# A change to a kernel

A Trainium2 kernel in raw Bass. Each change is traced through the code before it is run; then its result is given, and at the end why.

## The inputs

From the reference program:

~~~python
kernel_name = 'mk_adaln_d1_jaxref_r8_2d4b5d'
~~~

The reference program's inputs, by name, type and shape:

~~~text
L0_attn_hidden_states: float32 [4, 1024, 256]
L0_attn_w_qkv: float32 [768, 256]
L0_attn_b_qkv: float32 [768]
L0_attn_w_out: float32 [256, 256]
L0_attn_b_out: float32 [256]
L0_ffn_down_w: float32 [256, 128]
L0_ffn_down_b: float32 [128]
L0_ffn_up_w: float32 [128, 256]
L0_ffn_up_b: float32 [256]
L0_ffn_router_w: float32 [256, 8]
L0_ffn_router_b: float32 [8]
L0_ffn_shared_w1: float32 [128, 128]
L0_ffn_shared_b1: float32 [128]
L0_ffn_shared_w2: float32 [128, 128]
L0_ffn_shared_b2: float32 [128]
L0_ffn_core_w: float32 [256, 256]
L0_ffn_core_b: float32 [256]
L0_ffn_e0_w1: float32 [128, 128]
L0_ffn_e0_b1: float32 [128]
L0_ffn_e0_w2: float32 [128, 128]
L0_ffn_e0_b2: float32 [128]
L0_ffn_e1_w1: float32 [128, 256]
L0_ffn_e1_b1: float32 [256]
L0_ffn_e1_w2: float32 [256, 128]
L0_ffn_e1_b2: float32 [128]
L0_ffn_e2_w1: float32 [128, 384]
L0_ffn_e2_b1: float32 [384]
L0_ffn_e2_w2: float32 [384, 128]
L0_ffn_e2_b2: float32 [128]
L0_ffn_e3_w1: float32 [128, 512]
L0_ffn_e3_b1: float32 [512]
L0_ffn_e3_w2: float32 [512, 128]
L0_ffn_e3_b2: float32 [128]
L0_ffn_e4_w1: float32 [128, 128]
L0_ffn_e4_b1: float32 [128]
L0_ffn_e4_w2: float32 [128, 128]
L0_ffn_e4_b2: float32 [128]
L0_ffn_e5_w1: float32 [128, 256]
L0_ffn_e5_b1: float32 [256]
L0_ffn_e5_w2: float32 [256, 128]
L0_ffn_e5_b2: float32 [128]
L0_ffn_e6_w1: float32 [128, 384]
L0_ffn_e6_b1: float32 [384]
L0_ffn_e6_w2: float32 [384, 128]
L0_ffn_e6_b2: float32 [128]
L0_ffn_e7_w1: float32 [128, 512]
L0_ffn_e7_b1: float32 [512]
L0_ffn_e7_w2: float32 [512, 128]
L0_ffn_e7_b2: float32 [128]
L0_c: float32 [4, 256]
L0_wmod: float32 [256, 1536]
~~~

## The kernel

This version passes the check below. Parts that the changes do not touch are left out, as marked.

~~~python
import concourse.bass as bass
from concourse import mybir
from contextlib import ExitStack
B, S, D, L = 4, 1024, 256, 128
P = 128
DC = D // P
TB = S // P
CH = 512
HB = S // CH
NCH = B * HB
TC = CH // P
HID = [128, 256, 384, 512, 128, 256, 384, 512]
E = len(HID)
# ... lines 14 to 27 left out
AX = mybir.AxisListType.X
class Chain:
# ... lines 30 to 35 left out
    def link(self, ins):
        self.eng.wait_ge(self.sem, self.mark(ins))
    def hold(self, ins, idle):
        hold(self.eng, self.sem, self.mark(ins), idle)
def hold(eng, sem, value, idle):
    eng.wait_ge(sem, value)
    eng.sem_inc(idle, 1)
# ... lines 43 to 52 left out
def adaln_block(nc, a, out):
    ctx = ExitStack()
    attn = ExitStack()
    K = Kept()
    K.hf_dram = nc.dram_tensor("hf_dram", (NCH, P, DC, CH), fp32, kind="Internal").ap()
    K.gates_dram = nc.dram_tensor("gates_dram", (NCH, TC, E, P), fp32, kind="Internal").ap()
    K.rows_dram = nc.dram_tensor("rows_dram", (B, 4, D), fp32, kind="Internal").ap()
    with ctx, attn:
        def keep(name, shape, dt=fp32, c=ctx):
            return c.enter_context(nc.sbuf_tensor(name, shape, dt))
        K.sems = lambda *names: [ctx.enter_context(nc.semaphore(n)) for n in names]
        K.idle = {}
        for e in ("dve", "pool", "pe", "sp"):
            K.idle[e], = K.sems("idle_" + e)
        K.x_all = keep("x_all", [P, B * TB, D])
        K.w1h = keep("w1h", [P, NU, P], fp32r)
        K.w1l = keep("w1l", [P, NU, P], fp32r)
        K.w2h = keep("w2h", [P, NU, L], fp32r)
        K.w2l = keep("w2l", [P, NU, L], fp32r)
        K.downh = keep("downh", [P, DC, L], fp32r)
        K.downl = keep("downl", [P, DC, L], fp32r)
        K.coreh = keep("coreh", [P, DC, D], fp32r)
        K.corel = keep("corel", [P, DC, D], fp32r)
        K.uph = keep("uph", [P, D], fp32r)
        K.upl = keep("upl", [P, D], fp32r)
        K.b1c = keep("b1c", [P, NU])
        K.a0c = keep("a0c", [P, NU])
        K.b2c = keep("b2c", [P, GROUPS])
        K.u0 = keep("u0", [P, E, L])
        K.downbc = keep("downbc", [P, 1])
        K.ident = keep("ident", [P, P])
        K.ones2 = keep("ones2", [P, 2])
        K.g0h = keep("g0h", [P, CH], fp32r)
        K.g0l = keep("g0l", [P, CH], fp32r)
        K.negc = keep("negc", [P, E])
        K.cb = keep("cb", [P, GROUPS])
        K.call = keep("call", [P, 1])
        K.rb_bc = keep("rb_bc", [P, E])
        K.iota8 = keep("iota8", [P, E])
        K.lt = keep("lt", [P, TB, 2 * E])
        K.lo8 = K.lt[:, :, 0:E]
        K.m8 = keep("m8", [P, TB, E])
        K.ix = keep("ix", [P, TB, E], u32)
        K.ixf = keep("ixf", [P, TB, 2])
        K.d8 = keep("d8", [P, TB, E])
        K.e8 = K.d8
        K.ssum = keep("ssum", [P, TB])
        K.dp = keep("dp", [P, TB])
        K.g0 = keep("g0", [P, TB])
        K.g1 = keep("g1", [P, TB])
        K.k0 = keep("k0", [P, TB, E])
        K.k1 = K.m8
        K.gates = K.k0
        K.gt = keep("gt", [TB * E, P])
        K.Ah = keep("Ah", [P, DC, D], fp32r, attn)
        K.Al = keep("Al", [P, DC, D], fp32r, attn)
        K.Mh = keep("Mh", [P, DC, D], fp32r, attn)
        K.Ml = keep("Ml", [P, DC, D], fp32r, attn)
        K.bqk = keep("bqk", [P, DC], fp32, attn)
        K.xhat = keep("xhat", [P, TB, D], fp32, attn)
        K.halfneg = keep("halfneg", [P, TB], fp32, attn)
        K.norm = {}
# ... lines 115 to 118 left out
        K.modc = keep("modc", [P, B, 4, DC], fp32, attn)
        K.rwp = keep("rwp", [P, DC, P], fp32r, attn)
        K.rwh = keep("rwh", [P, DC, P], fp32r, attn)
        (K.b1_in, K.x0_in, K.x_in, K.rows_stored, K.xvar_ready, K.xrstd_ready, K.xshift_ready, K.xhat_ready,
         K.lt_read, K.d_ready, K.e_ready, K.gates_ready, K.gt_ps, K.gt_made, K.gt_stored,
         K.h_split, K.dn_ps, K.gf_ready, K.g_ready, K.c_ps, K.c_made) = K.sems(
            "b1_in", "x0_in", "x_in", "rows_stored", "xvar_ready", "xrstd_ready", "xshift_ready", "xhat_ready",
            "lt_read", "d_ready", "e_ready", "gates_ready", "gt_ps", "gt_made", "gt_stored",
            "h_split", "dn_ps", "gf_ready", "g_ready", "c_ps", "c_made")
# ... lines 128 to 131 left out
def aggregate(v, dc, n, lo, hi, sem):
# ... lines 133 to 135 left out
    v.tensor_scalar(n.ve[:, lo:hi], n.mv[:, lo:hi, 1], LN_EPS, None, ALU.add).then_inc(sem, 1)
def shift(v, n, lo, hi, sem):
    v.scalar_tensor_tensor(n.nmr[:, lo:hi], n.mv[:, lo:hi, 0], -1.0, n.rstd[:, lo:hi], ALU.mult, ALU.mult).then_inc(sem, 1)
def normalise(nc, n, dst, t, src, sem):
    nc.scalar.activation(dst, src, ACT.Identity, scale=n.rstd[:, t:t + 1], bias=n.nmr[:, t:t + 1]).then_inc(sem, 1)
def route(v, dve, dc, K, f, part):
    every = [P, TB, E]
    if part == 0:
        dve.wait_ge(K.lt_read, f + 2)
        dc.link(v.tensor_tensor(K.lo8, K.lt[:, :, 0:E], K.lt[:, :, E:2 * E], ALU.add))
        dc.hold(v.tensor_tensor(K.lo8, K.lo8, K.rb_bc[:].unsqueeze(1).to_broadcast(every), ALU.add), K.idle["dve"])
# ... lines 147 to 154 left out
    elif part == 1:
        dve.wait_ge(K.e_ready, f * 2 + 1)
        dc.link(v.reduce_sum(K.ssum[:], K.e8[:], AX))
        dc.link(v.reciprocal(K.ssum[:], K.ssum[:]))
        dc.link(v.tensor_tensor(K.dp[:], K.e8[:, :, 1], K.e8[:, :, 0], ALU.subtract))
        v.tensor_tensor(K.dp[:], K.dp[:], K.ssum[:], ALU.mult).then_inc(K.d_ready, 1)
# ... lines 161 to 163 left out
    else:
        dve.wait_ge(K.e_ready, f * 2 + 2)
        dc.link(v.tensor_scalar(K.g0[:], K.g1[:], 1.0, None, ALU.add))
        dc.link(v.reciprocal(K.g0[:], K.g0[:]))
        dc.link(v.tensor_tensor(K.g1[:], K.g1[:], K.g0[:], ALU.mult))
        v.tensor_tensor(K.k0[:], K.k0[:], K.g0[:].unsqueeze(2).to_broadcast(every), ALU.mult)
        dc.link(v.tensor_tensor(K.k1[:], K.k1[:], K.g1[:].unsqueeze(2).to_broadcast(every), ALU.mult))
        v.tensor_tensor(K.gates[:], K.k0[:], K.k1[:], ALU.add).then_inc(K.gates_ready, 1)
# ... lines 172 to 175 left out
def turn_gates(nc, pe, K, f, dst):
    hold(pe, K.gates_ready, f + 1, K.idle["pe"])
# ... lines 178 to 186 left out
def prepare(nc, a, K):
    setup = ExitStack()
    with setup:
# ... lines 190 to 217 left out
        with nc.Block() as block:
            @block.sync
            def _(sp):
                wm = a["wmod"].rearrange("(c p) n -> p c n", p=P)
                sp.dma_start(wqkv[:], a["w_qkv"].rearrange("(c p) i -> p c i", p=P)).then_inc(wq_in, 16)
                sp.dma_start(wmod[:, :, 0:3 * D], wm[:, :, 0:3 * D]).then_inc(wmodA_in, 16)
                sp.dma_start(K.x_all[:, 0:TB, :], a["x"][0].rearrange("(p t) d -> p t d", t=TB)).then_inc(K.x0_in, 16)
                sp.dma_start(wmod[:, :, 3 * D:6 * D], wm[:, :, 3 * D:6 * D]).then_inc(wmodB_in, 16)
                for b in range(1, B):
                    sp.dma_start(K.x_all[:, b * TB:(b + 1) * TB, :],
                                 a["x"][b].rearrange("(p t) d -> p t d", t=TB)).then_inc(K.x_in, 16)
                sp.wait_ge(grow_made, 1)
                sp.dma_start(K.rows_dram, grow[:]).then_inc(K.rows_stored, 16)
# ... lines 231 to 250 left out
            def _(act):
# ... lines 252 to 261 left out
                act.dma_start(K.b2c[:, 0:1], a["shared_b2"].rearrange("(p n) -> p n", n=1)).then_inc(K.b1_in, 16)
                act.dma_start(K.downbc[:], a["down_b"].rearrange("(p n) -> p n", n=1)).then_inc(K.b1_in, 16)
                for e in range(E):
                    n, u = HID[e] // P, FIRST_UNIT[e + 1]
                    act.dma_start(K.b1c[:, u:u + n], a[f"e{e}_b1"].rearrange("(p n) -> p n", n=n)).then_inc(K.b1_in, 16)
                    act.dma_start(K.b2c[:, e + 1:e + 2], a[f"e{e}_b2"].rearrange("(p n) -> p n", n=1)).then_inc(K.b1_in, 16)
# ... lines 268 to 271 left out
            def _(dve):
# ... lines 273 to 277 left out
                dc.link(v.tensor_scalar(sig[:], sig[:], 1.0, None, ALU.add))
                dc.link(v.reciprocal(sig[:], sig[:]))
                v.tensor_tensor(sc[:], crow[:], sig[:], ALU.mult).then_inc(sc_made, 1)
# ... lines 281 to 301 left out
                def columns_read(n, sem):
                    dve.wait_ge(sem, 1)
                    for w in (0, 1):
                        for k in range(DC):
                            src = bank[n][:, (w * DC + k) * B:(w * DC + k + 1) * B]
                            v.tensor_scalar(K.modc[:, :, 2 * n + w, k], src, float(w), None, ALU.add)
                columns_read(0, modA_ps)
                dve.wait_ge(brow_ps, 1)
                v.tensor_tensor(bvo_bc[:], bank[7][:, 0:D], bo_bc[:], ALU.add)
# ... lines 311 to 314 left out
                for e, h in enumerate(HID):
                    v.tensor_scalar(K.rb_bc[:, e:e + 1], rbraw[:, e:e + 1], -COST_LAMBDA * (2 * L * h), None, ALU.add)
# ... lines 317 to 319 left out
                v.tensor_scalar(s, src, 0.0, 2.0, ALU.is_ge, ALU.mult)
                dc.link(v.tensor_scalar(g, src, -1.0, 0.25, ALU.mult, ALU.max))
                dc.link(v.tensor_tensor(g, src, g, ALU.max))
                dc.link(v.tensor_scalar(s, s, -1.0, None, ALU.add))
                dc.link(v.tensor_tensor(g, g, s, ALU.mult))
                v.tensor_tensor(grow[:, 3, :], grow[:, 0, :], bvo_bc[0:B, :], ALU.mult)
                dve.wait_ge(rows_in, 32)
                dc.link(v.tensor_tensor(grow[:, 2, :], upb[:], coreb[:], ALU.add))
                v.tensor_tensor(grow[:, 2, :], grow[:, 2, :], grow[:, 1, :], ALU.mult).then_inc(grow_made, 1)
# ... lines 329 to 380 left out
def attention(nc, a, K, attn):
# ... lines 382 to 412 left out
    ob = [psc.enter_context(nc.psum_tensor(f"ob{k}", [P, 512], fp32)) for k in range(2)]
# ... lines 414 to 417 left out
    c_bank = ob[1][:, D:D + 2 * E].rearrange("p (e two) -> p e two", two=2)[:, :, 0]
# ... lines 419 to 464 left out
    with nc.Block() as block:
        @block.sync
        def _(sp):
            sp.wait_ge(K.rows_stored, 16)
            sp.dma_start(gv_bc[:], K.rows_dram[:, 3, :].partition_broadcast(P)).then_inc(gv_in, 16)
            sp.dma_start(ga_bc[:], K.rows_dram[:, 0, :].partition_broadcast(P)).then_inc(ga_in, 16)
            for k, piece in enumerate(pieces):
                if k >= 2:
                    sp.wait_ge(w_taken, k - 1)
                sp.dma_start(staged(k), piece[0]).then_inc(w_in[k % 2], 16)
            sp.wait_ge(stored[0], (B - 1) * 16)
            sp.wait_ge(pt_ready, B * TB - 1)
            sp.dma_start(first_h, K.hf_dram[0]).then_inc(first_h_in, 16)
        @block.gpsimd
        def _(pool):
            g = nc.gpsimd
            pc = Chain(pool, p_s)
            def split_piece(k):
# ... lines 483 to 487 left out
                if scale != 1.0:
                    pc.link(g.tensor_scalar(wtmp[:].unsqueeze(1), raw, scale, 0.0, ALU.mult, ALU.add))
                    raw = wtmp[:].unsqueeze(1)
                pc.link(g.tensor_scalar(hi, raw, 1.0, 0.0, ALU.mult, ALU.add))
                pc.link(g.tensor_tensor(lo, raw, hi.bitcast(fp32), ALU.subtract))
                if expert is not None:
                    for j in range(shape[0]):
                        u = FIRST_UNIT[expert + 1] + j
                        pc.link(g.tensor_scalar(wtmp[:], raw[:, j, :], K.a0c[:, u:u + 1], 0.0, ALU.mult, ALU.add))
                        pc.link(g.tensor_tensor(K.u0[:, expert, :], K.u0[:, expert, :], wtmp[:], ALU.add))
# ... lines 498 to 504 left out
            for b in range(B):
                pool.wait_ge(xhat_ready, (b + 1) * TB)
                rows = x_all[:, b * TB:(b + 1) * TB, :]
                g.tensor_tensor(rows, rows, gv_bc[:, b:b + 1, :].to_broadcast([P, TB, D]), ALU.add).then_inc(xp_ready, 1)
# ... lines 509 to 515 left out
        def _(dve):
            v = nc.vector
            idle = K.idle["dve"]
# ... lines 519 to 534 left out
            def row_max(b, t):
                dve.wait_ge(sc_ready, b * TB + t + 1)
                dc.link(v.reduce_max(mx[:, t:t + 1], sc[:, t % 2, :], AX))
                v.tensor_scalar(negm[:, t:t + 1], mx[:, t:t + 1], -SCORE_SCALE, None, ALU.mult).then_inc(negm_ready, 1)
            def residual(b, t, gates_too):
# ... lines 540 to 543 left out
                dc.link(v.scalar_tensor_tensor(ot[:], ob[t % 2][:, 0:D], rinv[:, t:t + 1],
                                               ga_bc[:, bass.ds(b, 1), :].rearrange("p a d -> p (a d)"), ALU.mult, ALU.mult))
                v.tensor_tensor(row(b * TB + t), ot[:], row(b * TB + t), ALU.add).then_inc(x1_ready, 1)
            def stats1(b, t):
                hold(dve, x1_ready, b * TB + t + 1, idle)
                return v.bn_stats(norm["F"].stat[:, t, :], row(b * TB + t))
            def queries_low(p, n):
                half, c = n // 2, n % 2
                cols = slice(half * CH, (half + 1) * CH)
                dve.wait_ge(qh_ready, p * 4 + n + 1)
                v.scalar_tensor_tensor(ql[:, c, cols], quad[n], bqk[:, c:c + 1], qh[:, c, cols].bitcast(fp32),
                                       ALU.add, ALU.subtract).then_inc(ql_ready, 1)
            def values_low(p, n):
                dve.wait_ge(vh_ready, p * 4 + n + 1)
                pair = slice(2 * n, 2 * n + 2)
                v.tensor_tensor(vl[:, pair, :].rearrange("p t d -> p (t d)"), vbank[n],
                                vh[:, pair, :].rearrange("p t d -> p (t d)").bitcast(fp32), ALU.subtract).then_inc(vl_ready, 1)
            def take_logits(f):
                dve.wait_ge(lt_ready, (f + 1) * HB)
                v.tensor_copy(K.lt[:].rearrange("p t e -> p (t e)"), ob[0][:, 0:TB * 2 * E]).then_inc(lt_read, 1)
            def tiles(b, routed, more):
                nP, nF = norm["P"], norm["F"]
                for t in range(TB):
                    dve.wait_ge(pth_ready, b * TB + t + 1)
                    v.tensor_tensor(pTl[:].rearrange("p t q -> p (t q)"), ptp[:],
                                    pTh[:].rearrange("p t q -> p (t q)").bitcast(fp32), ALU.subtract).then_inc(ptl_ready, 1)
                    if t + 2 < TB:
                        row_max(b, t + 2)
                    if more and t >= TB - 2:
                        split_keys(b + 1, t - TB + 2)
                    if more and t == TB - 1:
                        queries_low(b + 1, 0)
                        queries_low(b + 1, 1)
                    if not more and t == TB - 1:
                        split_ffn(b, 0)
                    if t >= 2:
                        stats1(b, t - 2)
                    if t == 1:
                        dve.wait_ge(xp_ready, b + 1)
                    if t:
                        residual(b, t - 1, routed and t - 1 == GATES_TILE)
                    if routed and t < 3:
                        route(v, dve, dc, K, b - 1, t)
                    if more and t < 4:
                        for k in (2 * t, 2 * t + 1):
                            last = v.bn_stats(nP.stat[:, k, :], row((b + 1) * TB + k))
                        if t == 3:
                            dc.hold(last, idle)
                            aggregate(v, dc, nP, 0, TB, xvar_ready)
                    if t == 4:
                        v.tensor_copy(cur[:, 1].unsqueeze(1), modc[:, bass.ds(b, 1), 2:4, :]).then_inc(cur_ready, 1)
                        if more:
                            v.tensor_copy(cur[:, 0].unsqueeze(1), modc[:, bass.ds(b + 1, 1), 0:2, :]).then_inc(cur_ready, 1)
                            dve.wait_ge(xrstd_ready, b + 2)
                            shift(v, nP, 0, TB, xshift_ready)
                    if t == 5:
                        hold(dve, x1_ready, b * TB + 5, idle)
                        aggregate(v, dc, nF, 0, TC, fvar_ready)
                    if t == 6:
                        dve.wait_ge(frstd_ready, 2 * b + 1)
                        shift(v, nF, 0, TC, fshift_ready)
                stats1(b, TB - 2)
            def boundary(f, has_last, has_next):
                p, nP, nF = f + 1, norm["P"], norm["F"]
                if not has_last:
                    v.tensor_copy(cur[:, 0], modc[:, 0, 0:2, :]).then_inc(cur_ready, 1)
                    split_keys(p, 0)
                    split_keys(p, 1)
                    queries_low(p, 0)
                    queries_low(p, 1)
                if has_last:
                    residual(f, TB - 1, False)
                    dc.hold(stats1(f, TB - 1), idle)
                    aggregate(v, dc, nF, TC, TB, fvar_ready)
                if has_next:
                    queries_low(p, 2)
                    queries_low(p, 3)
                if has_last and not has_next:
                    dve.wait_ge(first_h_in, 16)
                    dc.link(v.tensor_copy(first_high, first_h))
                    v.tensor_tensor(first_low, first_h, first_high.bitcast(fp32), ALU.subtract).then_inc(K.h_split, 1)
                if has_last:
                    dve.wait_ge(frstd_ready, 2 * f + 2)
# ... lines 627 to 638 stand in the diff
                    values_low(p, 2)
                if has_last:
                    split_ffn(f, 1)
                if has_next:
                    values_low(p, 3)
                    row_max(p, 0)
                    row_max(p, 1)
                if has_last and not has_next:
# ... lines 647 to 652 stand in the diff
                    dve.sem_inc(lt_read, 1)
                if not has_last:
                    dve.wait_ge(K.x_in, 16 * (B - 1))
                    dve.wait_ge(ga_in, 16)
            boundary(-1, False, True)
            tiles(0, False, True)
            n0 = dc.n
            with dve.Fori(0, B - 2) as f:
                dc.base, dc.n = f * DVE_LINKS_A + n0, 0
                boundary(f, True, True)
                tiles(f + 1, True, True)
                assert dc.n == DVE_LINKS_A, dc.n
            dc.base, dc.n = (B - 2) * DVE_LINKS_A + n0, 0
            boundary(B - 2, True, True)
            tiles(B - 1, True, False)
            boundary(B - 1, True, False)
        @block.scalar
        def _(act):
            sa = nc.scalar.activation
            def softmax(b, t):
                act.wait_ge(negm_ready, b * TB + t + 1)
                if t >= 2:
                    act.wait_ge(pt_ready, b * TB + t - 1)
                sa(prob[:, t % 2, :], sc[:, t % 2, :], ACT.Exp, bias=negm[:, t:t + 1], scale=SCORE_SCALE,
                   accum_out=rsum[:, t:t + 1]).then_inc(p_ready, 1)
            def ffn_stored(count):
                for half in range(HB):
                    act.wait_ge(stored[half], count * 16)
            def modulate_keys(p, half):
                if half == 0:
                    act.wait_ge(cur_ready, 2 * p + 1)
                    if not (isinstance(p, int) and p < 2):
                        ffn_stored(p - 1)
                for c in range(DC):
                    n = 2 * half + c
                    act.wait_ge(turned, p * 4 + n + 1)
                    if half:
                        act.wait_ge(ht_ready, p * 4 + c + 1)
                    sa(hfull[:, c, :], quad[n], ACT.Identity, scale=cur[:, 0, 1, c:c + 1],
                       bias=cur[:, 0, 0, c:c + 1]).then_inc(hfull_ready, 1)
            def modulate_ffn(f, half, has_next):
                if half == 0:
                    act.wait_ge(cur_ready, 2 * f + 2)
                    if has_next:
                        act.wait_ge(ht_ready, f * 4 + 8)
                    else:
                        ffn_stored(f)
                for c in range(DC):
                    n = 2 * half + c
                    act.wait_ge(fturned, f * 4 + n + 1)
                    sa(hff[half][:, c, :], quad[n], ACT.Identity, scale=cur[:, 1, 1, c:c + 1],
                       bias=cur[:, 1, 0, c:c + 1]).then_inc(hff_ready, 1)
                act.wait_ge(hff_ready, f * 4 + 2 * half + 2)
                act.dma_start(K.hf_dram[bass.ds(f * HB + half, 1)].rearrange("a p c t -> p (a c) t"), hff[half][:]).then_inc(stored[half], 16)
            def queries_high(p, n):
                half, c = n // 2, n % 2
                act.wait_ge(q_ps, p * 4 + n + 1)
                sa(qh[:, c, half * CH:(half + 1) * CH], quad[n], ACT.Identity, bias=bqk[:, c:c + 1]).then_inc(qh_ready, 1)
            def values_high(p, n):
                act.wait_ge(v_ps, p * 4 + n + 1)
                sa(vh[:, 2 * n:2 * n + 2, :].rearrange("p t d -> p (t d)"), vbank[n], ACT.Copy).then_inc(vh_ready, 1)
            def logits(f, half):
                act.wait_ge(lg_ps, f * HB + half + 1)
                if half:
                    act.wait_ge(lt_ready, f * HB + half)
                sa(lg[:], lg_bank[half][0:2 * E, :], ACT.Copy).then_inc(lg_ready, 1)
            def normalise_next(p, lo, hi):
                act.wait_ge(xshift_ready, p + 1)
                for t in range(lo, hi):
                    normalise(nc, norm["P"], xhat[:, t, :], t, row(p * TB + t), xhat_ready)
            def normalise_ffn(f, half):
                act.wait_ge(fshift_ready, 2 * f + half + 1)
                for t in range(half * TC, (half + 1) * TC):
                    normalise(nc, norm["F"], xhat[:, t, :], t, row(f * TB + t), xhatF_ready)
            def tiles(b, routed, more):
                softmax(b, 0)
                for t in range(TB):
                    act.wait_ge(pt_ready, b * TB + t + 1)
                    sa(pTh[:].rearrange("p t q -> p (t q)"), ptp[:], ACT.Copy).then_inc(pth_ready, 1)
                    if routed and t in (1, 2):
# ... lines 733 to 750 left out
            def boundary(f, has_last, has_next):
                p = f + 1
                if not has_last:
# ... lines 754 to 758 left out
                if has_next:
                    queries_high(p, 2)
                    queries_high(p, 3)
                if has_last and has_next:
                    modulate_ffn(f, 0, True)
                if has_next:
                    values_high(p, 0)
                    values_high(p, 1)
                elif has_last:
                    logits(f, 0)
                if has_last:
                    normalise_ffn(f, 1)
                if has_next:
                    values_high(p, 2)
                if has_last and has_next:
                    logits(f, 0)
                if has_last and not has_next:
                    act.wait_ge(K.dn_ps, 1)
                    sa(first_g, vbank[1], ACT.Gelu, bias=K.downbc[:]).then_inc(K.gf_ready, 1)
                if has_last:
                    modulate_ffn(f, 1, has_next)
                if has_next:
                    values_high(p, 3)
                if has_last:
# ... lines 783 to 789 left out
        def _(pe):
            mm = nc.tensor.matmul
            idle = K.idle["pe"]
# ... lines 793 to 804 left out
            def turn_ffn(f, half):
                turn(xhat[:, half * TC:(half + 1) * TC, :], half, xhatF_ready, f * TB + (half + 1) * TC, fturned)
# ... lines 807 to 812 left out
                    last.then_inc(q_ps, 1)
            def values(p, n):
                for j in range(2):
                    t = 2 * n + j
                    for k in range(DC):
                        last = matmul3(nc, vbank[n][:, j * D:(j + 1) * D], ht(k, slice(t * P, (t + 1) * P)),
                                       (K.Mh[:, k, :], K.Ml[:, k, :]), k == 0, k == DC - 1)
                last.then_inc(v_ps, 1)
            def scores(b, t):
                for half in range(HB):
                    for k in range(DC):
                        cols = slice(t * P, (t + 1) * P)
                        last = matmul3(nc, sc[:, t % 2, half * CH:(half + 1) * CH], (qh[:, k, cols], ql[:, k, cols]),
                                       ht(k, slice(half * CH, (half + 1) * CH)), k == 0, k == DC - 1)
                last.then_inc(sc_ready, 1)
            def router(f, half):
                pe.wait_ge(f_ready, f * 4 + 2 * half + 2)
                for k in range(DC):
                    mm(lg_bank[half], K.rwp[:, k, :], fh[:, k, :], start=(k == 0), stop=False)
                    last = mm(lg_bank[half], K.rwh[:, k, :], fl[:, k, :], start=False, stop=(k == DC - 1))
                last.then_inc(lg_ps, 1)
            def turn_logits(f, half):
                hold(pe, lg_ready, f * HB + half + 1, idle)
                for t in range(TC):
                    n = half * TC + t
                    last = nc.tensor.transpose(ob[0][:, n * 2 * E:(n + 1) * 2 * E], lg[:, t * P:(t + 1) * P],
                                               ident[0:2 * E, 0:2 * E])
                last.then_inc(lt_ready, 1)
            def tiles(b, routed, more):
                for t in range(TB):
                    pe.wait_ge(p_ready, b * TB + t + 1)
                    if t == 0:
                        pe.wait_ge(vl_ready, b * 4 + 4)
                    else:
                        pe.wait_ge(ptl_ready, b * TB + t)
                    for k in range(TB):
                        last = nc.tensor.transpose(ptp[:, k * P:(k + 1) * P], prob[:, t % 2, k * P:(k + 1) * P], ident[:])
                    last.then_inc(pt_ready, 1)
                    if t + 2 < TB:
                        scores(b, t + 2)
                    elif more:
                        turn_keys(b + 1, t + 2 - TB)
                    elif t == TB - 1:
                        turn_ffn(b, 0)
                    if more and t == TB - 1:
                        queries(b + 1, 0)
                    pe.wait_ge(ptl_ready, b * TB + t + 1)
                    if t >= 2:
                        pe.wait_ge(x1_ready, b * TB + t - 1)
                    if t == 0:
                        pe.wait_ge(lt_read, b + 1)
                    if routed and t == GATES_TILE:
                        turn_gates(nc, pe, K, b - 1, gt_bank)
                    for k in range(TB):
                        last = matmul3(nc, ob[t % 2][:, 0:D], (pTh[:, k, :], pTl[:, k, :]),
                                       (vh[:, k, :], vl[:, k, :]), k == 0, k == TB - 1)
                    last.then_inc(pv_ready, 1)
            def boundary(f, has_last, has_next):
                p = f + 1
                if not has_last:
                    turn_keys(p, 0)
                    turn_keys(p, 1)
                    queries(p, 0)
                if has_next:
                    queries(p, 1)
                    pe.wait_ge(ql_ready, p * 4 + 2)
                if has_last and has_next:
                    turn_ffn(f, 0)
                if has_next:
                    values(p, 0)
                    values(p, 1)
                if has_last:
                    pe.wait_ge(x1_ready, f * TB + TB)
                if has_next:
                    values(p, 2)
                if has_last:
                    router(f, 0)
                if has_next:
                    pe.wait_ge(ql_ready, p * 4 + 4)
                elif has_last:
# ... lines 893 to 904 stand in the diff
                    pe.wait_ge(vl_ready, p * 4 + 3)
                    turn_logits(f, 0)
                if has_next:
                    scores(p, 0)
                if has_last:
                    router(f, 1)
                if has_next:
                    scores(p, 1)
                if has_last:
                    turn_logits(f, 1)
            sequences(pe, boundary, tiles)
    psc.close()
def experts(nc, out, K, ctx):
    def sbt(name, shape, dt=fp32):
        return ctx.enter_context(nc.sbuf_tensor(name, shape, dt))
    x_all, b1c, b2c = K.x_all, K.b1c, K.b2c
    negc, call = K.negc, K.call
    gh = (K.g0h, sbt("g1h", [P, CH], fp32r))
    gl = (K.g0l, sbt("g1l", [P, CH], fp32r))
    h_split, dn_ps, gf_ready, g_ready = K.h_split, K.dn_ps, K.gf_ready, K.g_ready
    w1h, w1l, w2h, w2l = K.w1h, K.w1l, K.w2h, K.w2l
    NA, NPRE, NG, LAG = 6, 3, 3, 4
    assert NU % NPRE == 0 and GROUPS % NG == 0 and (HB * NU) % NA == 0
    GX_AT, GX_SPLIT_AT, H_AT, DOWN_AT, GF_AT, GF_SPLIT_AT = (11, 18), (13, 20), (7, 12), 14, 15, 17
    Y_AT, OUT_AT, OD_AT = LAG + 2, LAG + 4, LAG + 5
    hin = sbt("hin", [P, HB, DC, CH])
    hh = sbt("hh", [P, DC, CH], fp32r)
    hl = sbt("hl", [P, DC, CH], fp32r)
    gf = sbt("gf", [P, CH])
    gxf = sbt("gxf", [P, DC, CH])
    gxh = sbt("gxh", [P, DC, CH], fp32r)
    gxl = sbt("gxl", [P, DC, CH], fp32r)
    af = sbt("af", [P, NA, CH])
    ah = sbt("ah", [P, NA, CH], fp32r)
    al = sbt("al", [P, NA, CH], fp32r)
    gbc = sbt("gbc", [P, E, CH])
    y = sbt("y", [P, HB, CH])
    yh = sbt("yh", [P, CH], fp32r)
    yl = sbt("yl", [P, CH], fp32r)
    te = sbt("te", [P, NG, CH])
    od = sbt("od", [P, TC, D])
    mod_bc = sbt("mod_bc", [P, B, 2, D])
    psc = ExitStack()
    pre = psc.enter_context(nc.psum_tensor("pre", [P, NPRE, CH], fp32))
    acc = psc.enter_context(nc.psum_tensor("acc", [P, NG, CH], fp32))
    op = psc.enter_context(nc.psum_tensor("op", [P, 2, CH], fp32))
    dn = op[:, 0, :]
    gates_in = K.sems(*[f"gates_in{e}" for e in range(E)])
    (mod_in, h_in, gxf_ready, gx_ready, pre_ps, af_ready, al_ready, a_used,
     te_ready, y0_ready, add_ready, yl_ready, out_ps, od_ready, xr_ready, of_ready, sent, d2_s) = K.sems(
        "mod_in", "h_in", "gxf_ready", "gx_ready", "pre_ps", "af_ready",
        "al_ready", "a_used", "te_ready", "y0_ready", "add_ready", "yl_ready", "out_ps", "od_ready", "xr_ready", "of_ready",
        "sent", "d2_s")
    ROUTE_AT, GATES_AT = 3, 8
    gt_bank = op[0:TB * E, 1, 0:P]
    SPILLS = {g: LAST_UNIT[g] + LAG + 1 >= NU for g in range(GROUPS)}
    def slot(half, u):
        return (half * NU + u) % NA
    def chunks(eng, body):
        for half in range(HB):
            body(0, half, half > 0, True)
        with eng.Fori(1, B - 1) as b:
            for half in range(HB):
                body(b, half, True, True)
        for half in range(HB):
            body(B - 1, half, True, half < HB - 1)
    def following(b, half):
        return (b, half + 1) if half + 1 < HB else (b + 1, 0)
    def preceding(b, half):
        return (b, half - 1) if half else (b - 1, HB - 1)
    def hf_at(b, half):
        return K.hf_dram[bass.ds(b * HB + half, 1)].rearrange("a p c t -> p (a c) t")
    def gates_at(b, half, e):
        return K.gates_dram[bass.ds(b * HB + half, 1), :, e, :].rearrange("a t p -> (a t) p").partition_broadcast(P)
    def gate_rows(e):
        return gbc[:, e, :].rearrange("q (t p) -> q t p", t=TC)
    def out_at(b, half):
        o = out.rearrange("b (p h t) d -> b h p t d", h=HB, t=TC)
        return o[bass.ds(b, 1), half].rearrange("a p t d -> p (a t) d")
# ... lines 984 to 992 stand in the diff
                sp.dma_start(out_at(b, half), od[:]).then_inc(sent, 16)
# ... lines 994 to 999 stand in the diff
                    sp.dma_start(hin[:, 1 - half], hf_at(*following(b, half))).then_inc(h_in, 16)
                if prev:
                    store(*preceding(b, half))
                if more:
                    if prev:
                        sp.wait_ge(K.gt_stored, 16 * B)
                    for e in range(E):
                        hold(sp, te_ready, i * E + e + 1, K.idle["sp"])
                        sp.dma_start(gate_rows(e), gates_at(*following(b, half), e)).then_inc(gates_in[e], 16)
            chunks(sp, body)
            store(B - 1, HB - 1)
            sp.wait_ge(sent, 16 * NCH)
        @block.scalar
        def _(act):
            sa = nc.scalar.activation
            def body(b, half, prev, more):
                i = b * HB + half
                for u in range(NU):
                    s = slot(half, u)
                    act.wait_ge(pre_ps, i * NU + u + 1)
                    if prev or u >= NA:
                        act.wait_ge(a_used, i * NU + u - NA + 1)
                    sa(af[:, s, :], pre[:, u % NPRE, :], ACT.Gelu, bias=b1c[:, u:u + 1])
                    sa(ah[:, s, :], pre[:, u % NPRE, :], ACT.Gelu, bias=b1c[:, u:u + 1]).then_inc(af_ready, 1)
                    if isinstance(i, int) and i == 0 and u == GATES_AT + 1:
                        act.wait_ge(K.gt_ps, B)
                        sa(K.gt[:], gt_bank, ACT.Copy).then_inc(K.gt_made, 1)
                        store_gates(act, K, B - 1)
                    if isinstance(i, int) and i == 0 and u == ROUTE_AT + 1:
                        route_exp(nc, act, K, B - 1, 0)
                        route_exp(nc, act, K, B - 1, 1)
                    if u in GX_AT:
                        c = GX_AT.index(u)
                        if c == 0:
                            act.wait_ge(h_in, (i + 1) * 16)
                        if c == 0 and prev:
                            act.wait_ge(gx_ready, i * DC)
                        sa(gxf[:, c, :], hin[:, half, c, :], ACT.Gelu).then_inc(gxf_ready, 1)
                    if u == GF_AT and more:
                        act.wait_ge(dn_ps, i + 2)
                        act.wait_ge(g_ready, i + 1)
                        sa(gf[:], dn[:], ACT.Gelu, bias=K.downbc[:]).then_inc(gf_ready, 1)
            chunks(act, body)
        @block.vector
        def _(dve):
            v = nc.vector
            dc = Chain(dve, d2_s)
# ... lines 1047 to 1053 stand in the diff
                dve.wait_ge(a_used, i * NU + LAST_UNIT[g] + 1)
                if g == 0:
                    v.tensor_scalar(y[:, half, :], acc[:, 0, :], call[:], None, ALU.add).then_inc(y0_ready, 1)
                else:
                    e = g - 1
                    dve.wait_ge(gates_in[e], (i + 1) * 16)
                    if g > NG:
                        dve.wait_ge(add_ready, i * E + g - NG)
                    elif prev:
                        dve.wait_ge(add_ready, i * E + min(g - (NG - 1), 0))
                    v.scalar_tensor_tensor(te[:, g % NG, :], acc[:, g % NG, :], negc[:, e:e + 1], gbc[:, e, :],
                                           ALU.add, ALU.mult).then_inc(te_ready, 1)
            def sum_parts(b, half):
                dve.wait_ge(add_ready, (b * HB + half + 1) * E)
                split(yh[:], yl[:], y[:, half, :], yl_ready)
            def outputs(b, half, n):
                i = b * HB + half
                dve.wait_ge(out_ps, i * 2 + n + 1)
                v.tensor_tensor(od[:, 2 * n:2 * n + 2, :].rearrange("p t d -> p t d"),
                                op[:, n, :].rearrange("p (t d) -> p t d", t=2),
                                mod_bc[:, bass.ds(b, 1), 0, :].to_broadcast([P, 2, D]), ALU.mult).then_inc(od_ready, 1)
            def body(b, half, prev, more):
                i = b * HB + half
                first = links[0] if not prev else links[0] + FIRST_LINKS + (i - 1) * DVE_LINKS_B
                dc.base, dc.n = first, 0
                for u in range(NU):
                    s = slot(half, u)
                    for g in range(GROUPS):
                        due = LAST_UNIT[g] + LAG + 1
                        if due == u:
                            group(b, half, g, prev)
                        if due - NU == u and prev:
                            group(*preceding(b, half), g)
                    dve.wait_ge(af_ready, i * NU + u + 1)
                    v.tensor_tensor(al[:, s, :], af[:, s, :], ah[:, s, :].bitcast(fp32), ALU.subtract).then_inc(al_ready, 1)
                    if not prev and u in (ROUTE_AT, ROUTE_AT + 1, ROUTE_AT + 2):
                        route(v, dve, dc, K, B - 1, u - ROUTE_AT)
# ... lines 1091 to 1097 stand in the diff
                        outputs(*preceding(b, half), 1)
                    if u in GX_SPLIT_AT:
                        c = GX_SPLIT_AT.index(u)
                        dve.wait_ge(gxf_ready, i * DC + c + 1)
                        split(gxh[:, c, :], gxl[:, c, :], gxf[:, c, :], gx_ready)
                    if u in H_AT and more:
                        c = H_AT.index(u)
                        if c == 0:
                            dve.wait_ge(h_in, (i + 2) * 16)
                        dc.link(v.tensor_copy(hh[:, c, :], hin[:, 1 - half, c, :]))
                        ins = v.tensor_tensor(hl[:, c, :], hin[:, 1 - half, c, :], hh[:, c, :].bitcast(fp32), ALU.subtract)
                        if c == DC - 1:
                            ins.then_inc(h_split, 1)
                    if u == GF_SPLIT_AT and more:
                        dve.wait_ge(gf_ready, i + 2)
                        split(gh[1 - half][:], gl[1 - half][:], gf[:], g_ready)
                assert dc.n == (DVE_LINKS_B if prev and more else FIRST_LINKS if more else dc.n), (dc.n, prev, more)
                dc.base = dc.base + dc.n
                dc.n = 0
            chunks(dve, body)
            for g in range(GROUPS):
                if SPILLS[g]:
                    group(B - 1, HB - 1, g)
            sum_parts(B - 1, HB - 1)
            dve.wait_ge(sent, 16 * (NCH - 1))
            outputs(B - 1, HB - 1, 0)
            outputs(B - 1, HB - 1, 1)
        @block.gpsimd
        def _(pool):
            g = nc.gpsimd
            pool.wait_ge(mod_in, 16)
            def add(b, half, e):
                i = b * HB + half
                if e:
                    pool.wait_ge(add_ready, i * E + e)
                else:
                    pool.wait_ge(y0_ready, i + 1)
                pool.wait_ge(te_ready, i * E + e + 1)
                g.tensor_tensor(y[:, half, :], y[:, half, :], te[:, (e + 1) % NG, :], ALU.add).then_inc(add_ready, 1)
            def rows(b, half):
                return x_all[:, bass.ds((b * HB + half) * TC, TC), :]
            def finish(b, half):
                i = b * HB + half
                hold(pool, xr_ready, i + 1, K.idle["pool"])
                hold(pool, od_ready, 2 * (i + 1), K.idle["pool"])
                g.tensor_tensor(od[:], od[:], rows(b, half), ALU.add).then_inc(of_ready, 1)
            def residual(b, half):
                g.tensor_tensor(rows(b, half), rows(b, half),
                                mod_bc[:, bass.ds(b, 1), 1, :].to_broadcast([P, TC, D]), ALU.add).then_inc(xr_ready, 1)
            def body(b, half, prev, more):
                if prev:
                    for e in range(E):
                        if SPILLS[e + 1]:
                            add(*preceding(b, half), e)
                own = [e for e in range(E) if not SPILLS[e + 1]]
                for e in own[:2]:
                    add(b, half, e)
                if prev:
                    finish(*preceding(b, half))
                residual(b, half)
                for e in own[2:]:
                    add(b, half, e)
            chunks(pool, body)
            for e in range(E):
                if SPILLS[e + 1]:
                    add(B - 1, HB - 1, e)
            finish(B - 1, HB - 1)
        @block.tensor
        def _(pe):
            mm = nc.tensor.matmul
            def second(b, half, u):
                i, g, s = b * HB + half, UNITS[u][0], slot(half, u)
                pe.wait_ge(al_ready, i * NU + u + 1)
                if u == FIRST_UNIT[g]:
                    if g > NG:
                        pe.wait_ge(te_ready, i * E + g - NG)
                    elif g == NG:
                        pe.wait_ge(y0_ready, i + 1)
                    elif prev_any(i):
                        pe.wait_ge(te_ready, i * E + g - (NG - 1))
# ... lines 1178 to 1180 left out
            def prev_any(i):
                return not (isinstance(i, int) and i == 0)
# ... lines 1183 to 1251 left out
~~~

## The check

Each version is built for the chip and then run in the instruction-level simulator with its race detector on. The run must end, and the outputs must be finite and agree with the reference within bounds. A version can fail by a data race, a semaphore race, a deadlock, NaN or inf, wrong values, a read of memory that it has not written, or a refusal by the build. The simulator fills memory that was never written with NaN and refuses most reads of bytes that still belong to an earlier tile.

## Change 1, to the kernel above

~~~diff
--- before.py
+++ after.py
@@ -627,12 +627,6 @@
                     shift(v, nF, TC, TB, fshift_ready)
                 if has_last and has_next:
                     split_ffn(f, 0)
-                if has_last and not has_next:
-                    dve.wait_ge(K.c_ps, 1)
-                    v.tensor_scalar(K.negc[:], c_bank, -1.0, None, ALU.mult)
-                    v.tensor_scalar(K.cb[:, 0:1], K.b2c[:, 0:1], 0.1, None, ALU.mult)
-                    dc.link(v.tensor_tensor(K.cb[:, 1:], c_bank, K.b2c[:, 1:], ALU.add))
-                    v.reduce_sum(K.call[:], K.cb[:], AX).then_inc(K.c_made, 1)
                 if has_next:
                     values_low(p, 0)
                     values_low(p, 1)
@@ -647,6 +641,11 @@
                     dve.wait_ge(K.gf_ready, 1)
                     dc.link(v.tensor_copy(K.g0h[:], first_g))
                     v.tensor_tensor(K.g0l[:], first_g, K.g0h[:].bitcast(fp32), ALU.subtract).then_inc(K.g_ready, 1)
+                    dve.wait_ge(K.c_ps, 1)
+                    v.tensor_scalar(K.negc[:], c_bank, -1.0, None, ALU.mult)
+                    v.tensor_scalar(K.cb[:, 0:1], K.b2c[:, 0:1], 0.1, None, ALU.mult)
+                    dc.link(v.tensor_tensor(K.cb[:, 1:], c_bank, K.b2c[:, 1:], ALU.add))
+                    v.reduce_sum(K.call[:], K.cb[:], AX).then_inc(K.c_made, 1)
                 if has_last:
                     take_logits(f)
                 else:
@@ -893,12 +892,13 @@
                     turn_logits(f, 0)
                     pe.wait_ge(K.h_split, 1)
                     down(nc, K, vbank[1], lambda k: first_high[:, k, :], lambda k: first_low[:, k, :])
+                if has_last:
+                    turn_ffn(f, 1)
+                if has_last and not has_next:
                     pe.wait_ge(w_taken, len(pieces))
                     for e in range(E):
                         last = mm(ob[1][:, D + 2 * e:D + 2 * e + 2], K.u0[:, e, :], K.ones2[:], start=True, stop=True)
                     last.then_inc(K.c_ps, 1)
-                if has_last:
-                    turn_ffn(f, 1)
                 if has_next:
                     values(p, 3)
                 if has_last and has_next:
@@ -984,9 +984,9 @@
     with nc.Block() as block:
         @block.sync
         def _(sp):
-            sp.dma_start(hin[:, 0], hf_at(0, 0)).then_inc(h_in, 16)
             for e in range(E):
                 sp.dma_start(gate_rows(e), gates_at(0, 0, e)).then_inc(gates_in[e], 16)
+            sp.dma_start(hin[:, 0], hf_at(0, 0)).then_inc(h_in, 16)
             sp.dma_start(mod_bc[:], K.rows_dram[:, 1:3, :].partition_broadcast(P)).then_inc(mod_in, 16)
             def store(b, half):
                 hold(sp, of_ready, b * HB + half + 1, K.idle["sp"])
@@ -994,6 +994,7 @@
             def body(b, half, prev, more):
                 i = b * HB + half
                 if more:
+                    hold(sp, h_in, 16 * (i + 1), K.idle["sp"])
                     hold(sp, g_ready, i + 1, K.idle["sp"])
                     if prev:
                         hold(sp, gxf_ready, i * DC, K.idle["sp"])
@@ -1047,7 +1048,6 @@
             def split(hi, lo, full, sem):
                 dc.link(v.tensor_copy(hi, full))
                 v.tensor_tensor(lo, full, hi.bitcast(fp32), ALU.subtract).then_inc(sem, 1)
-            dve.wait_ge(mod_in, 16)
             links = [dc.n]
             def group(b, half, g, prev=True):
                 i = b * HB + half
@@ -1091,7 +1091,9 @@
                     if prev and u == Y_AT:
                         sum_parts(*preceding(b, half))
                     if prev and u == OD_AT:
-                        if not (isinstance(i, int) and i == 1):
+                        if isinstance(i, int) and i == 1:
+                            dve.wait_ge(mod_in, 16)
+                        else:
                             dve.wait_ge(sent, 16 * (i - 1))
                         outputs(*preceding(b, half), 0)
                     if prev and u == OD_AT + 1:
~~~

### Trace

1. Hunks in order.
   - Attention DVE, last boundary: the `c_ps` wait, `negc`, `cb`, `call` and `c_made` block leaves its place before `split_ffn(f, 1)`.
   - It returns after the `g0h`/`g0l` split and before `take_logits`.
   - Attention PE: the `w_taken` wait and eight `ob[1]` matmuls move behind `turn_ffn(f, 1)`.
   - Experts SP: the eight `gates_in` loads are issued before the first `hin` load.
   - Experts SP body: a new `hold` on `h_in` at `16 * (i + 1)`.
   - Experts DVE: the opening `mod_in` wait goes; it returns at `i == 1`, `u == OD_AT`.

2. Could the last boundary (f=3) deadlock? PE order is now router 0, `turn_logits(f, 0)`, `h_split`, `down`, `turn_ffn(f, 1)`, c matmuls, router 1. DVE gives `h_split` before `split_ffn(f, 1)`. ACT runs `logits(f, 0)`, `normalise_ffn(f, 1)`, then `dn_ps`, Gelu, `modulate_ffn(f, 1)`. `turn_ffn` needs `xhatF_ready`, raised before ACT waits on `dn_ps`. DVE then gets `hff` data, `gf_ready`, `c_ps`. The c matmuls need only `w_taken`, which counts Pool's weight work. No printed wait closes a cycle.

3. What did the old early `c_ps` wait also protect? It placed router 0 before `split_ffn(f, 1)` rewrites `fh`/`fl`. `split_ffn` is left out, but its half-1 input comes from `hff`, and ACT waits `fturned >= f*4 + n + 1`. Those transposes follow router 0 on PE, and the Trainium skill's TensorE page says matmuls complete in program order. The write-after-read order survives through `fturned`.

4. Is `ob[1]` free when the c matmuls write? The final residual reads `ob[1][:, 0:D]`; PE waits `x1_ready, f * TB + TB` first. The writes use columns 256 to 271, two per expert, each `start=True, stop=True`. Per the PSUM page, `start` clears bits, not data, so earlier pairs stay. DVE reads after `c_ps`.

5. Can a later PE write meet the delayed DVE read of `ob[1]`? Formerly the read preceded `f_ready` for half 1; now router 1 can run beside it. `turn_logits` targets `ob[0]`. Router 1 targets `lg_bank[1]`, whose definition is left out. In the steady boundary, values 0 and 1 are written before the `x1_ready` wait; `vl_ready, p * 4 + 3` guards `turn_logits` on `ob[0]`, which suggests value bank 2 there and bank 3 in `ob[1]`. Router 1 runs there with no wait for `values_low(p, 3)`, which DVE performs after `split_ffn(f, 1)`. A router bank in `ob[1]` would fit that passing order badly. The layout is an inference, so some risk remains.

6. Do the moved DVE operations keep their own dependencies? `cb[:, 1:]` is linked before `reduce_sum`; `cb[:, 0:1]` precedes that linked operation, so one operation intervenes and the wait on the later one covers it. The Chain numbering follows emission, and only the straight-line last boundary is permuted; `DVE_LINKS_A` counts the loop, where this block is absent. `c_bank` is the sole PSUM tensor input. Any waiter on `c_made` is in omitted lines; `negc` and `call` are next printed in the experts Block.

7. Initial loads: gates and `hin` have separate buffers and semaphores, so swapping issue order removes no guard on either buffer. The ACT wait `h_in >= (i + 1) * 16` stays.

8. Can the new hold hang? At i=0 it needs 16, given by the first `hin` load already issued. At i=3, one initial load plus loads from i=0,1,2 total 64, equal to 16*4. At i=6, the last with `more`, 112 is available from seven loads. It also keeps two `h_in` loads from overlapping, which the DMA page warns about for a shared semaphore. The expression form matches `16 * (i - 1)` in loops. `idle` has no printed waiter.

9. Does DVE read `mod_bc` before its moved wait? The only printed DVE reader is `outputs`. The first call is `outputs(*preceding(b, half), 0)` at i=1, u=9. There i is a Python int, so `dve.wait_ge(mod_in, 16)` is emitted directly before it; n=1 follows at u=10. For i=2 and later the `sent, 16 * (i - 1)` wait is unchanged, and i=1 had none before. Pool retains its own `mod_in` wait. The `links` value is independent of this wait.

10. Nothing printed fails. The riskiest access is the later `c_bank` read beside router 1 and `turn_logits(f, 1)`; `c_ps` closes the producer side, and `ob[0]` as the transpose target closes one later writer. The router bank is only inferred. The forecast is a pass.

Verdict before the run: it passes the check (chance of passing: 86 in 100).

### Result

The version passed the check.

## Why change 1 passed

A near version failed with a semaphore race:

~~~text
SemaphoreRace: Activation (I-4281) waits for semaphore $201 h_in >= 16, which can be met by SP (I-3915) (incremented it to 16) and also by SP (I-3919) (incremented it to 32): on hardware the wait may pass after either.
~~~

From that version to this one:

~~~diff
--- before.py
+++ after.py
@@ -995,4 +995,5 @@
                 i = b * HB + half
                 if more:
+                    hold(sp, h_in, 16 * (i + 1), K.idle["sp"])
                     hold(sp, g_ready, i + 1, K.idle["sp"])
                     if prev:
~~~

The weak spot is `h_in` at i=0. SP issues the `hin[:, 0]` load, then the `hin[:, 1 - half]` load on the same semaphore. `hold(sp, g_ready, i + 1, ...)` asks only for 1, which the attention block raises from `first_h` under `first_h_in`, so it says nothing of `h_in`.

The added `hold(sp, h_in, 16 * (i + 1), K.idle["sp"])` makes SP see 16 before it issues the second load. The near version lacks it: the message says ACT's wait for 16 can be met by I-3915 (to 16) or I-3919 (to 32). The rule comes from that message, and the Trainium skill's DMA page agrees: two DMAs in flight on one semaphore can fill each other's count.

For i of 1 or more, the code already orders the loads: `g_ready` i+1 needs `gf_ready`, `dn_ps` and `h_split`, which follow DVE's `h_in` wait.

In the kernel before the change, DVE's opening `mod_in` wait followed a load issued after the first `hin` load. No run isolates what ordered `h_in` there.

On a chip. No chip run of this version is shown, and a pass in the simulator leaves that open.

The trace in hindsight. The forecast was right. Step 8 decided it: the hold "keeps two `h_in` loads from overlapping". Its counts recompute: 16, 64 and 112 for i=0, 3 and 6. It did not say that i=0 alone lacks another guard.

Step 7's "removes no guard" was not tested against the checker's ordering of `h_in`. Step 9 treated the moved `mod_in` wait only as protection of `mod_bc`.

Steps 3 and 5 rested on the left-out `split_ffn` and on a guessed router bank; the pass settles for the simulator that neither races there.

When DMA issue order changes or an early wait moves, check, for each semaphore that successive loads share, and that some engine waits on below the total, whether the next load's increments are ordered after the earlier full count or after that wait, the first trip above all.
